# A change to a kernel

A Trainium2 kernel in raw Bass. Each change is traced through the code before it is run; then its result is given, and at the end why.

## The inputs

From the reference program:

~~~python
kernel_name = 'mk_xattn_ffn_d1_seqx_r2_9a55a3'
~~~

The reference program's inputs, by name, type and shape:

~~~text
x: float32 [2, 2048, 512]
ctx_1024: float32 [2, 77, 512]
L0_xattn_Wq: float32 [512, 512]
L0_xattn_bq: float32 [512]
L0_xattn_Wk: float32 [512, 512]
L0_xattn_bk: float32 [512]
L0_xattn_Wv: float32 [512, 512]
L0_xattn_bv: float32 [512]
L0_xattn_Wo: float32 [512, 512]
L0_xattn_bo: float32 [512]
L0_ffn_Wg: float32 [512, 2048]
L0_ffn_bg: float32 [2048]
L0_ffn_Wu: float32 [512, 2048]
L0_ffn_bu: float32 [2048]
L0_ffn_Wd: float32 [2048, 512]
L0_ffn_bd: float32 [512]
L0_ffn_Wq: float32 [512, 512]
L0_ffn_keys: float32 [4, 64, 2, 64]
L0_ffn_down_embed: float32 [2048, 512]
L0_ffn_up_embed: float32 [2048, 512]
~~~

## The kernel

This version passes the check below.

~~~python
from contextlib import ExitStack
import concourse.bass as bass
from concourse import mybir
B, T, D = 2, 2048, 512
S, NH, E = 77, 16, 32
F = 2048
NEXP, H, NK, TOP = 2048, 4, 64, 8
P = 128
EPS = 1e-5
KD = D // P
FB = F // P
EB = NEXP // P
ST = 512
TT = ST // P
NST = B * T // ST
HG = P // E
SW = HG * S
NS = NH * S
NC = -(-NS // P)
VW = 3 * E
NX = NEXP // NK
RING = 3
FIRST_RETRIEVAL = 7
LEAD = 9
ROWS = 3 * D
SLOT = 2 * ROWS
EH = 8
FAR = -3.0e38
def first_head(c):
    return (P * c) // S
def last_head(c):
    return min(NH - 1, (P * c + P - 1) // S)
class Engine:
    def __init__(self, engine, sem):
        self.engine, self.sem, self.count, self.seen = engine, sem, 0, {}
    def wait(self, *tokens):
        for t in tokens:
            if t is None:
                continue
            sem, value = t
            if self.seen.get(id(sem), 0) < value:
                self.seen[id(sem)] = value
                self.engine.wait_ge(sem, value)
    def do(self, make, *tokens):
        self.wait(*tokens)
        self.count += 1
        make(self.engine).then_inc(self.sem, 1)
        return (self.sem, self.count)
    def quiet(self, make, *tokens):
        self.wait(*tokens)
        make(self.engine)
    def last(self):
        return (self.sem, self.count) if self.count else None
class Dma:
    def __init__(self, sem):
        self.sem, self.count = sem, 0
    def start(self, eng, out, in_, *tokens):
        eng.wait(*tokens)
        self.count += 16
        eng.engine.dma_start(out, in_).then_inc(self.sem, 16)
        return (self.sem, self.count)
def program(nc, x, ctx_in, aWq, abq, aWk, abk, aWv, abv, aWo, abo,
            Wg, bg, Wu, bu, Wd, bd, rWq, rkeys, down, up, out):
    f32, f32r, bf16 = mybir.dt.float32, mybir.dt.float32r, mybir.dt.bfloat16
    ALU, ACT, AX = mybir.AluOpType, mybir.ActivationFunctionType, mybir.AxisListType
    stack = ExitStack()
    with stack:
        def sb(name, shape, dt=f32):
            return stack.enter_context(nc.sbuf_tensor(name, shape, dt))
        def sem(name):
            return stack.enter_context(nc.semaphore(name))
        PE, DVE = Engine(nc.tensor, sem("s_tensor")), Engine(nc.vector, sem("s_vector"))
        ACTE, POOL = Engine(nc.scalar, sem("s_scalar")), Engine(nc.gpsimd, sem("s_pool"))
        SP = Engine(nc.sync, None)
        def dma(name):
            return Dma(sem(name))
        bank = [stack.enter_context(nc.psum_tensor(f"bank{i}", [P, 512], f32)) for i in range(8)]
        bank_free = [[] for _ in range(8)]
        def f(ap):
            return ap.bitcast(f32)
        def take_bank(*banks):
            for b in banks:
                PE.wait(*bank_free[b])
                bank_free[b] = []
        def mm(o, l, r, first, final, loose=False):
            PE.quiet(lambda e: e.matmul(o, l, r, start=first, stop=final, skip_group_check=loose))
        def mm_end(o, l, r, first, final, *tokens, loose=False):
            return PE.do(lambda e: e.matmul(o, l, r, start=first, stop=final, skip_group_check=loose), *tokens)
        def three(o, lH, lL, rH, rL, first, final, loose=False):
            mm(o, lH, rH, first, False, loose=loose)
            mm(o, lH, rL, False, False, loose=loose)
            return mm_end(o, lL, rH, False, final, loose=loose)
        def flip(b, col, src, *tokens, rows=P, cols=P):
            return PE.do(lambda e: e.transpose(bank[b][0:cols, col:col + rows], src, ident[0:rows, 0:rows]),
                         *tokens)
        def part(src, high, low, *tokens, col=None):
            if col is None:
                th = ACTE.do(lambda e: e.activation(high, src, ACT.Copy), *tokens)
                tl = DVE.do(lambda e: e.tensor_tensor(low, src, f(high), ALU.subtract), th)
            else:
                th = ACTE.do(lambda e: e.activation(high, src, ACT.Identity, bias=col), *tokens)
                tl = DVE.do(lambda e: e.scalar_tensor_tensor(low, src, col, f(high), ALU.add, ALU.subtract), th)
            return th, tl
        kv_dram = nc.dram_tensor("kv_scratch", (B, P, 2 * NS + 2 * NC * VW), f32).ap()
        wq_dram = nc.dram_tensor("wq_scratch", (KD, P, 2, KD, P), f32).ap()
        wo_dram = nc.dram_tensor("wo_scratch", (P, 2 * KD * D), f32).ap()
        w2_dram = nc.dram_tensor("w2_scratch", (P, 2 * KD * D), f32).ap()
        mlp_dram = nc.dram_tensor("mlp_scratch", (FB, P, SLOT), f32).ap()
        exp_dram = nc.dram_tensor("expert_scratch", (EB, P, 4 * D), f32).ap()
        x1_dram = nc.dram_tensor("x1_scratch", (2, P, TT, D), f32).ap()
        ident = sb("ident", [P, P])
        bias_col = sb("bias_col", [P, 2 * KD + 2 * FB])
        bo_row, bd_row = sb("bo_row", [P, D]), sb("bd_row", [P, D])
        iota = sb("iota", [P, NK])
        rank_code = sb("rank_code", [P, TOP])
        t_id0 = POOL.do(lambda e: e.memset(ident[:, :], 0.0))
        t_id = POOL.do(lambda e: e.affine_select(out=ident[:, :], in_=ident[:, :], compare_op=ALU.not_equal,
                                                 fill=1.0, base=0, pattern=[[-1, P]], channel_multiplier=1), t_id0)
        POOL.do(lambda e: e.iota(iota[:, :], pattern=[[1, NK]], base=0, channel_multiplier=0,
                                 allow_small_or_imprecise_dtypes=True))
        POOL.do(lambda e: e.iota(rank_code[:, :], pattern=[[1, TOP]], base=-TOP, channel_multiplier=0,
                                 allow_small_or_imprecise_dtypes=True))
        early = ExitStack()
        def tmp(name, shape, dt=f32):
            return early.enter_context(nc.sbuf_tensor(name, shape, dt))
        d_const, d_kv, d_image = dma("s_const"), dma("s_kv"), dma("s_image")
        d_pieces, d_ctx, d_keys = dma("s_pieces"), dma("s_ctx"), dma("s_keys")
        mats = {"k": aWk, "v": aWv, "q": aWq, "o": aWo, "2": rWq}
        wraw = {n: tmp(f"raw_{n}", [P, KD, D]) for n in mats}
        d_mat = {n: dma(f"s_raw_{n}") for n in mats}
        braw = tmp("braw", [P, P])
        bv_row = tmp("bv_row", [P, D])
        craw = tmp("craw", [P, B, D])
        t_c = d_ctx.start(SP, craw[0:S, :, :], ctx_in.rearrange("b s d -> s b d"))
        t_mat = {"k": d_mat["k"].start(SP, wraw["k"][:, :, :], aWk.rearrange("(k p) n -> p k n", p=P))}
        nb = 2 * KD + 2 * FB
        at = 0
        for src, n in ((abq, KD), (abk, KD), (bg, FB), (bu, FB)):
            d_const.start(SP, braw[at:at + n, :], src.rearrange("(n p) -> n p", p=P))
            at += n
        for dst, src in ((bo_row, abo), (bd_row, bd), (bv_row, abv)):
            t_b = d_const.start(SP, dst[:, :], src.unsqueeze(0).to_broadcast([P, D]))
        for n in ("v", "q", "o", "2"):
            t_mat[n] = d_mat[n].start(SP, wraw[n][:, :, :], mats[n].rearrange("(k p) n -> p k n", p=P))
        kblk = tmp("kblk", [P, KD * P])
        keyT = tmp("keyT", [P, KD * P])
        rqT = tmp("rqT", [P, 2, KD * P])
        wkvT = tmp("wkvT", [P, 2, KD, D])
        cT = tmp("cT", [P, B, KD * S])
        vrow = tmp("vrow", [P, B, D])
        kbd = tmp("kbd", [P, NS])
        vexp = tmp("vexp", [P, NC * VW])
        kbdH, kbdL = tmp("kbdH", [P, NS], f32r), tmp("kbdL", [P, NS], f32r)
        vexH, vexL = tmp("vexH", [P, NC * VW], f32r), tmp("vexL", [P, NC * VW], f32r)
        imgH, imgL = tmp("imgH", [P, KD, D], f32r), tmp("imgL", [P, KD, D], f32r)
        t_kz = DVE.do(lambda e: e.memset(kblk[:, :], 0.0))
        t_f = flip(7, 0, braw[0:nb, :], t_b, t_id, rows=nb, cols=P)
        t_bias = DVE.do(lambda e: e.tensor_copy(bias_col[:, :], bank[7][:, 0:nb]), t_f)
        bank_free[7] = [t_bias]
        bq_c = [bias_col[:, k:k + 1] for k in range(KD)]
        bk_c = [bias_col[:, KD + k:KD + k + 1] for k in range(KD)]
        bg_c = [bias_col[:, 2 * KD + k:2 * KD + k + 1] for k in range(FB)]
        bu_c = [bias_col[:, 2 * KD + FB + k:2 * KD + FB + k + 1] for k in range(FB)]
        for q in range(KD):
            for r in range(2):
                p_, h = (2 * q + r) // H, (2 * q + r) % H
                t_kp = d_keys.start(SP, kblk[r * NK:(r + 1) * NK, q * P + r * NK:q * P + (r + 1) * NK],
                                    rkeys[h, :, p_, :], t_kz)
        for w, n in enumerate(("k", "v")):
            for k in range(KD):
                take_bank(k)
                for r in range(KD):
                    t_f = flip(k, r * P, wraw[n][:, r, k * P:(k + 1) * P], t_mat[n])
                if k % 2:
                    t_w = ACTE.do(lambda e: e.activation(wkvT[:, w, k, :], bank[k][:, :], ACT.Copy), t_f)
                else:
                    t_w = t_w0 = DVE.do(lambda e: e.tensor_copy(wkvT[:, w, k, :], bank[k][:, :]), t_f)
                bank_free[k] = [t_w]
            t_wT = [t_w, t_w0]
        for b_ in range(B):
            take_bank(4)
            for k in range(KD):
                t_f = flip(4, k * S, craw[0:S, b_, k * P:(k + 1) * P], t_c, rows=S, cols=P)
            t_cT = DVE.do(lambda e: e.tensor_copy(cT[:, b_, :], bank[4][:, 0:KD * S]), t_f)
            bank_free[4] = [t_cT]
            c3 = cT[:, b_, :].rearrange("p (k n) -> p k n", k=KD)
            take_bank(5)
            PE.wait(*t_wT)
            for k in range(KD):
                t_v = mm_end(bank[5][0:S, :], c3[:, k, :], wkvT[:, 1, k, :], k == 0, k == KD - 1, t_cT)
            t_v = DVE.do(lambda e: e.tensor_tensor(vrow[0:S, b_, :], bank[5][0:S, :], bv_row[0:S, :], ALU.add), t_v, t_b)
            bank_free[5] = [t_v]
            t_z = DVE.do(lambda e: e.memset(vexp[:, :], 0.0), ACTE.last())
            for h in range(NH):
                r = h * S
                while r < (h + 1) * S:
                    c = r // P
                    n = min((h + 1) * S, (c + 1) * P) - r
                    col = c * VW + (h - first_head(c)) * E
                    t_p = d_pieces.start(SP, vexp[r - c * P:r - c * P + n, col:col + E],
                                         vrow[r - h * S:r - h * S + n, b_, h * E:(h + 1) * E], t_v, t_z)
                    r += n
            t_k0 = DVE.do(lambda e: e.memset(kbd[:, :], 0.0), ACTE.last())
            for g in range(KD):
                b = 6 + g % 2
                take_bank(b)
                for k in range(KD):
                    t_k = mm_end(bank[b][:, 0:S], wkvT[:, 0, k, g * P:(g + 1) * P], c3[:, k, :], k == 0, k == KD - 1)
                for r in range(HG):
                    rows = slice(r * E, (r + 1) * E)
                    col = g * SW + r * S
                    t_kb = DVE.do(lambda e: e.tensor_scalar(
                        kbd[rows, col:col + S], bank[b][rows, 0:S], bk_c[g][rows, :], None, ALU.add), t_k, t_k0)
                bank_free[b] = [t_kb]
            t_saved = (d_kv.sem, d_kv.count) if b_ else None
            DVE.wait(t_saved)
            th, tl = part(kbd[:, :], kbdH[:, :], kbdL[:, :], t_kb, t_saved)
            o = 0
            for src in (kbdH, kbdL):
                d_kv.start(SP, kv_dram[b_, :, o:o + NS], f(src[:, :]), th, tl)
                o += NS
            th, tl = part(vexp[:, :], vexH[:, :], vexL[:, :], t_p)
            for src in (vexH, vexL):
                t_kv_saved = d_kv.start(SP, kv_dram[b_, :, o:o + NC * VW], f(src[:, :]), th, tl)
                o += NC * VW
        take_bank(4)
        for q in range(KD):
            t_f = flip(4, q * P, kblk[:, q * P:(q + 1) * P], t_kp)
        t_keyT = DVE.do(lambda e: e.tensor_copy(keyT[:, :], bank[4][:, :]), t_f)
        bank_free[4] = [t_keyT]
        t_image = None
        for n in ("q", "o", "2"):
            DVE.wait(t_image)
            ACTE.wait(t_image)
            for k in range(KD):
                b = k
                take_bank(b)
                if n != "2":
                    for r in range(KD):
                        t_f = flip(b, r * P, wraw[n][:, r, k * P:(k + 1) * P], t_mat[n])
                else:
                    bb = 4 + k % 2
                    take_bank(bb)
                    for q in range(KD):
                        t_f = flip(bb, q * P, wraw[n][:, k, q * P:(q + 1) * P], t_mat[n])
                    t_r = DVE.do(lambda e: e.tensor_copy(rqT[:, k % 2, :], bank[bb][:, :]), t_f)
                    bank_free[bb] = [t_r]
                    for q in range(KD):
                        c = slice(q * P, (q + 1) * P)
                        t_f = mm_end(bank[b][:, c], rqT[:, k % 2, c], keyT[:, c], True, True, t_r, t_keyT)
                th, tl = part(bank[b][:, :], imgH[:, k, :], imgL[:, k, :], t_f)
                bank_free[b] = [th, tl]
            for i, src in enumerate((imgH, imgL)):
                if n == "q":
                    for g in range(KD):
                        t_image = d_image.start(SP, wq_dram[g, :, i, :, :], f(src[:, :, g * P:(g + 1) * P]), th, tl)
                else:
                    dst = wo_dram if n == "o" else w2_dram
                    t_image = d_image.start(SP, dst[:, i * KD * D:(i + 1) * KD * D],
                                            f(src[:, :, :]).rearrange("p k n -> p (k n)"), th, tl)
        everyone = [PE.last(), DVE.last(), ACTE.last(), POOL.last(), t_image, t_kv_saved]
        for e in (PE, DVE, ACTE, POOL, SP):
            e.wait(*everyone)
        early.close()
        ring = [sb(f"ring{i}", [P, SLOT], f32r) for i in range(RING)]
        raw = [sb(f"raw{i}", [P, D]) for i in range(2)]
        keysH, keysL = sb("keysH", [P, NS], f32r), sb("keysL", [P, NS], f32r)
        valsH, valsL = sb("valsH", [P, NC * VW], f32r), sb("valsL", [P, NC * VW], f32r)
        xt = sb("xt", [P, TT, D])
        zTs = [(sb(f"zT{i}H", [P, KD, ST], f32r), sb(f"zT{i}L", [P, KD, ST], f32r)) for i in range(2)]
        wide = sb("wide", [P, 2 * KD * ST], f32r)
        qH = wide[:, 0:KD * ST].rearrange("p (k t) -> p k t", k=KD)
        qL = wide[:, KD * ST:2 * KD * ST].rearrange("p (k t) -> p k t", k=KD)
        narrow = sb("narrow", [P, 2 * EH * P], f32r)
        eH = narrow[:, 0:EH * P].rearrange("p (c t) -> p c t", c=EH)
        eL = narrow[:, EH * P:2 * EH * P].rearrange("p (c t) -> p c t", c=EH)
        plain = sb("plain", [P, NC * P + D])
        probs = plain[:, 0:NC * P]
        att = plain[:, NC * P:NC * P + D]
        sims3 = sb("sims3", [P, D])
        sims = [plain[:, t * D:(t + 1) * D] for t in range(TT - 1)] + [sims3[:, :]]
        zn = sb("zn", [P, D])
        result = [sb(f"result{i}", [P, D]) for i in range(2)] + raw
        gate = [sb(f"gate{i}", [P, ST]) for i in range(2)]
        hidH = [sb(f"hid{i}H", [P, ST], f32r) for i in range(2)]
        hidL = [sb(f"hid{i}L", [P, ST], f32r) for i in range(2)]
        dense = [sb(f"dense{i}", [P, TT * P]) for i in range(2)]
        kept = [sb(f"kept{i}", [P, TT * P], bf16) for i in range(H)]
        spreadV, spreadG = sb("spreadV", [P, TT * P]), sb("spreadG", [P, TT * P])
        firsts = [sb(f"firsts{i}", [P, TT, H * NX]) for i in range(2)]
        seconds = [sb(f"seconds{i}", [P, TT, H * NK]) for i in range(2)]
        counts = [sb(f"counts{i}", [P, TT, H * NX], bf16) for i in range(2)]
        codes = [sb(f"codes{i}", [P, TT, H * NK], bf16) for i in range(2)]
        clamps = sb("clamps", [P, 2, TT])
        stats = sb("stats", [P, 2, 6])
        mv = sb("mv", [P, TT, 2])
        std, rstd = sb("std", [P, TT]), sb("rstd", [P, TT])
        mx, den, rden = (sb(n, [P, NH]) for n in ("mx", "den", "rden"))
        HT, HC = H * TOP, H * TOP * TOP
        top = sb("top", [P, 2 * HT])
        index = sb("index", [P, 2 * HT], mybir.dt.uint32)
        index_f = sb("index_f", [P, 2 * HT])
        cand = sb("cand", [P, HC])
        left = sb("left", [P, HC])
        weight = sb("weight", [P, HC])
        best, count, row, beyond = (sb(n, [P, HT]) for n in ("best", "count", "row", "beyond"))
        total, inv = sb("total", [P, H]), sb("inv", [P, H])
        onehot = sb("onehot", [P, H * TOP * NK], bf16)
        NB = FB + EB
        MLP, EXPERT = 0, 1
        pairs = [(kind, j) for j in range(FB) for kind in (MLP, EXPERT)]
        lead = [(MLP, j) for j in range(LEAD)]
        for j in range(EB):
            lead += [(EXPERT, j)] + ([(MLP, j + LEAD)] if j + LEAD < FB else [])
        order = lead + pairs * (NST - 1)
        d_ring = [dma(f"s_ring{i}") for i in range(RING)]
        d_save = [dma(f"s_save{i}") for i in range(RING)]
        d_raw = [dma(f"s_raw{i}") for i in range(2)]
        slot_ready, slot_free, t_written, made = {}, [None] * RING, {}, {}
        raw_free, raw_sent, raw_used = [[], []], [], [0]
        raw_order = []
        for kind, m in lead:
            cols = slice(m * P, (m + 1) * P)
            if kind == MLP:
                for W in (Wg, Wu):
                    raw_order.append((lambda r: r[:, :].rearrange("p (k n) -> p k n", k=KD),
                                      W[:, cols].rearrange("(k p) n -> p k n", p=P)))
            for W in (Wd,) if kind == MLP else (down, up):
                raw_order.append((lambda r: r[:, :], W[cols, :]))
        def send_raw():
            n = len(raw_sent)
            if n < len(raw_order):
                dst, src = raw_order[n]
                raw_sent.append(d_raw[n % 2].start(SP, dst(raw[n % 2]), src, *raw_free[n % 2]))
        def make_slot(n):
            s = n % RING
            mlp, j = order[n][0] == MLP, order[n][1]
            words = 3 * D if mlp else 2 * D
            tokens = []
            for c in range(3 if mlp else 2):
                r = raw_used[0]
                raw_used[0] += 1
                hi = ring[s][:, c * D:(c + 1) * D]
                lo = ring[s][:, words + c * D:words + (c + 1) * D]
                free = [slot_free[s], made.get(n - RING)]
                DVE.wait(*free)
                if not mlp and c == 0:
                    b = 6 + j % 2
                    take_bank(b)
                    for k in range(KD):
                        t_f = flip(b, k * P, raw[r % 2][:, k * P:(k + 1) * P], raw_sent[r])
                    th, tl = part(bank[b][:, :], hi, lo, t_f, *free)
                    bank_free[b] = [th, tl]
                    raw_free[r % 2] = [t_f]
                else:
                    th, tl = part(raw[r % 2][:, :], hi, lo, raw_sent[r], *free)
                    raw_free[r % 2] = [th, tl]
                tokens += [th, tl]
                send_raw()
            slot_ready[n] = tokens
            dst = mlp_dram[j] if mlp else exp_dram[j]
            t_written[order[n]] = made[n] = d_save[s].start(SP, dst, f(ring[s][:, 0:2 * words]), *tokens)
        def fill_slot(n):
            if n >= NB * NST:
                return
            if n < NB:
                make_slot(n)
                return
            s = n % RING
            mlp, j = order[n][0] == MLP, order[n][1]
            src = mlp_dram[j] if mlp else exp_dram[j]
            slot_ready[n] = [d_ring[s].start(SP, f(ring[s][:, 0:(6 if mlp else 4) * D]), src,
                                             slot_free[s], t_written[order[n]], made.get(n - RING))]
        x_v = x.rearrange("b (s t p) d -> (b s) p t d", t=TT, p=P)
        out_v = out.rearrange("b (s t p) d -> (b s) p t d", t=TT, p=P)
        d_x, d_x1 = dma("s_x"), dma("s_x1")
        d_wq = [dma(f"s_wq{i}") for i in range(2)]
        d_wide = dma("s_wide")
        d_res = [dma(f"s_res{i}") for i in range(TT)]
        d_out = [dma(f"s_out{i}") for i in range(TT)]
        x_sent, x1_saved, retrieved, spread_done = {}, {}, {}, {}
        stats_used, zn_used = [[], []], [None, None]
        def statistics(t, *tokens):
            ts = DVE.do(lambda e: e.bn_stats(stats[:, t % 2, :], xt[:, t, :]), *tokens, *stats_used[t % 2])
            tm = DVE.do(lambda e: e.bn_aggr(mv[:, t, :], stats[:, t % 2, :]), ts, zn_used[0])
            stats_used[t % 2] = [tm]
            return tm
        def normalise(zT, tm, t_z, row, t_row):
            te = DVE.do(lambda e: e.tensor_scalar(std[:, :], mv[:, :, 1], EPS, None, ALU.add), tm, zn_used[0])
            tq = ACTE.do(lambda e: e.activation(std[:, :], std[:, :], ACT.Sqrt), te)
            yield
            t_std = DVE.do(lambda e: e.reciprocal(rstd[:, :], std[:, :]), tq)
            def centre(t):
                tz = zn_used[0] = DVE.do(lambda e: e.tensor_scalar(
                    zn[:, :], xt[:, t, :], mv[:, t, 0:1], rstd[:, t:t + 1], ALU.subtract, ALU.mult), t_std, zn_used[1])
                t_row.append(POOL.do(lambda e: e.tensor_tensor(xt[:, t, :], xt[:, t, :], row[:, :], ALU.add), tz))
                return tz
            tz = centre(0)
            yield
            for t in range(TT):
                b = 6 + t % 2
                take_bank(b)
                for k in range(KD):
                    zn_used[1] = flip(b, k * P, zn[:, k * P:(k + 1) * P], tz)
                tok = slice(t * P, (t + 1) * P)
                src = bank[b][:, :].rearrange("p (k t) -> p k t", k=KD)
                th, tl = part(src, zT[0][:, :, tok], zT[1][:, :, tok], zn_used[1])
                bank_free[b] = [th, tl]
                t_z.append([th, tl])
                if t + 1 < TT:
                    tz = centre(t + 1)
                yield
        def send_x(i):
            x_sent[i] = d_x.start(SP, xt[:, :, :], x_v[i], x1_saved.get(i - 1), zn_used[0])
        def attention(i):
            zT = zTs[i % 2]
            t_x = x_sent.pop(i)
            if i % (NST // B) == 0:
                o = 0
                for dst, n in ((keysH, NS), (keysL, NS), (valsH, NC * VW), (valsL, NC * VW)):
                    d_kv.start(SP, f(dst[:, :]), kv_dram[i // (NST // B), :, o:o + n], PE.last())
                    o += n
            t_kv = (d_kv.sem, d_kv.count)
            def send_wq(g):
                c = (g % 2) * 2 * KD * P
                return d_wq[g % 2].start(SP, f(narrow[:, c:c + 2 * KD * P]),
                                         wq_dram[g].rearrange("p a k n -> p (a k n)"), PE.last())
            t_wq = {g: send_wq(g) for g in range(2)}
            yield
            for t in range(TT):
                tm = statistics(t, t_x)
                yield
            t_bo, t_z = [], []
            for _ in normalise(zT, tm, t_z, bo_row, t_bo):
                yield
            t_z = t_z[-1]
            for g in range(KD):
                b = 6 + g % 2
                take_bank(b)
                PE.wait(*t_z, t_wq[g])
                c = (g % 2) * 2 * KD * P
                for k in range(KD):
                    w = narrow[:, c + k * P:c + (k + 1) * P]
                    w_ = narrow[:, c + (KD + k) * P:c + (KD + k + 1) * P]
                    t_q = three(bank[b][:, :], w, w_, zT[0][:, k, :], zT[1][:, k, :], k == 0, k == KD - 1)
                th, tl = part(bank[b][:, :], qH[:, g, :], qL[:, g, :], t_q, col=bq_c[g])
                bank_free[b] = [th, tl]
                t_qs = [th, tl]
                if g + 2 < KD:
                    t_wq[g + 2] = send_wq(g + 2)
                yield
            t_pad = DVE.do(lambda e: e.memset(probs[:, NS:NC * P], 0.0))
            def scores(t, half):
                tok = slice(t * P, (t + 1) * P)
                for g in (2 * half, 2 * half + 1):
                    b = 6 + g % 2
                    take_bank(b)
                    PE.wait(*t_qs, t_kv)
                    c = slice(g * SW, (g + 1) * SW)
                    t_s = three(bank[b][:, 0:SW], qH[:, g, tok], qL[:, g, tok], keysH[:, c], keysL[:, c], True, True)
                    v = bank[b][:, 0:SW].rearrange("p (h s) -> p h s", h=HG)
                    hs = slice(g * HG, (g + 1) * HG)
                    pv = probs[:, c].rearrange("p (h s) -> p h s", h=HG)
                    t_m = DVE.do(lambda e: e.tensor_reduce(mx[:, hs], v, AX.X, ALU.max), t_s)
                    t_d = DVE.do(lambda e: e.tensor_tensor(
                        pv, v, mx[:, hs].unsqueeze(2).to_broadcast([P, HG, S]), ALU.subtract), t_m)
                    bank_free[b] = [t_d]
                if not half:
                    return None
                t_e = ACTE.do(lambda e: e.activation(probs[:, 0:NS], probs[:, 0:NS], ACT.Exp, scale=E ** -0.5), t_d)
                t_n = DVE.do(lambda e: e.tensor_reduce(den[:, :], probs[:, 0:NS].rearrange("p (h s) -> p h s", h=NH),
                                                       AX.X, ALU.add), t_e)
                t_r = DVE.do(lambda e: e.reciprocal(rden[:, :], den[:, :]), t_n)
                return t_e, t_r
            def turn_probs(c0, c1, t_e, banks):
                for b, lo in zip(banks, range(c0, c1, 4)):
                    hi = min(lo + 4, c1)
                    take_bank(b)
                    for c in range(lo, hi):
                        t_f = flip(b, (c - lo) * P, probs[:, c * P:(c + 1) * P], t_e, t_pad)
                    ap = lambda z: z[:, lo - c0:hi - c0, :].rearrange("p c t -> p (c t)")
                    th, tl = part(bank[b][:, 0:(hi - lo) * P], ap(eH), ap(eL), t_f)
                    bank_free[b] = [th, tl]
                return [th, tl]
            def products(c0, c1, b, t_parts):
                PE.wait(*t_parts)
                for c in range(c0, c1):
                    h0, h1 = first_head(c), last_head(c)
                    w = (h1 - h0 + 1) * E
                    t_o = three(bank[b][:, h0 * E:h0 * E + w], eH[:, c - c0, :], eL[:, c - c0, :],
                                valsH[:, c * VW:c * VW + w], valsL[:, c * VW:c * VW + w],
                                c == 0, c == NC - 1, loose=True)
                return t_o
            t_o3 = []
            for t in range(TT):
                tok = slice(t * P, (t + 1) * P)
                scores(t, 0)
                yield
                t_e, t_r = scores(t, 1)
                if t == TT - 1:
                    t_w = d_wide.start(SP, f(wide[:, :]), wo_dram, PE.last())
                yield
                yield
                parts_ = turn_probs(0, EH, t_e, (6, 7))
                yield
                take_bank(6)
                products(0, EH, 6, parts_)
                parts_ = turn_probs(EH, NC, t_e, (7,))
                yield
                t_o = products(EH, NC, 6, parts_)
                t_a = DVE.do(lambda e: e.tensor_tensor(
                    att.rearrange("p (h e) -> p h e", h=NH), bank[6][:, :].rearrange("p (h e) -> p h e", h=NH),
                    rden[:, :].unsqueeze(2).to_broadcast([P, NH, E]), ALU.mult), t_o, t_r)
                bank_free[6] = [t_a]
                yield
                take_bank(7)
                for k in range(KD):
                    t_f = flip(7, k * P, att[:, k * P:(k + 1) * P], t_a)
                th, tl = part(bank[7][:, :].rearrange("p (k t) -> p k t", k=KD), zT[0][:, :, tok], zT[1][:, :, tok], t_f)
                bank_free[7] = [th, tl]
                t_o3.append([th, tl])
                yield
            for t in range(TT):
                tok = slice(t * P, (t + 1) * P)
                b = 6 + t % 2
                take_bank(b)
                PE.wait(*t_o3[t], t_w)
                for k in range(KD):
                    t_y = three(bank[b][:, :], zT[0][:, k, tok], zT[1][:, k, tok], wide[:, k * D:(k + 1) * D],
                                wide[:, (KD + k) * D:(KD + k + 1) * D], k == 0, k == KD - 1)
                t_x1 = DVE.do(lambda e: e.tensor_tensor(xt[:, t, :], bank[b][:, :], xt[:, t, :], ALU.add), t_y, t_bo[t])
                bank_free[b] = [t_x1]
                tm = statistics(t, t_x1)
                yield
            t_w = d_wide.start(SP, f(wide[:, :]), w2_dram, PE.last())
            t_z2, t_bd = [], []
            for _ in normalise(zT, tm, t_z2, bd_row, t_bd):
                yield
            t_sim = []
            for t in range(TT):
                tok = slice(t * P, (t + 1) * P)
                b = 6 + t % 2
                take_bank(b)
                PE.wait(*t_z2[t], t_w)
                for k in range(KD):
                    t_y = three(bank[b][:, :], zT[0][:, k, tok], zT[1][:, k, tok], wide[:, k * D:(k + 1) * D],
                                wide[:, (KD + k) * D:(KD + k + 1) * D], k == 0, k == KD - 1)
                t_c = ACTE.do(lambda e: e.activation(sims[t], bank[b][:, :], ACT.Copy), t_y)
                bank_free[b] = [t_c]
                t_sim.append(t_c)
                yield
            x1_saved[i] = d_x1.start(SP, x1_dram[i % 2], xt[:, :, :], *t_bd)
            attended[i] = (t_sim, t_z2)
        attended = {}
        def retrieval(i, t):
            V = DVE.do
            i_ = i % 2
            first, second = firsts[i_][:, t, :], seconds[i_][:, t, :]
            code, row_n = codes[i_][:, t, :], counts[i_][:, t, :]
            t_sim = attended[i][0][t]
            sim = sims[t].rearrange("p (g n) -> p g n", g=2 * H)
            top3 = top[:, :].rearrange("p (g n) -> p g n", g=2 * H)
            for g in range(2 * H):
                t1 = V(lambda e: e.max(top3[:, g, :], sim[:, g, :]), t_sim)
                t1 = V(lambda e: e.max_index(index[:, g * TOP:(g + 1) * TOP], top3[:, g, :], sim[:, g, :]), t1)
                if g % 4 == 3:
                    yield
            t1 = V(lambda e: e.tensor_copy(index_f[:, :], index[:, :]), t1)
            t5 = V(lambda e: e.tensor_tensor(
                first.rearrange("p (h n) -> p h n", h=H), sim[:, 0:H, 0:NX],
                top3[:, 0:H, 0:1].to_broadcast([P, H, NX]), ALU.subtract), t1, *spread_done.get(i - 2, []))
            t5 = V(lambda e: e.tensor_tensor(
                second.rearrange("p (h n) -> p h n", h=H), sim[:, H:2 * H, :],
                top3[:, H:2 * H, 0:1].to_broadcast([P, H, NK]), ALU.subtract), t5)
            c4 = cand[:, :].rearrange("p (h a b) -> p h a b", h=H, a=TOP)
            for h in range(H):
                t2 = V(lambda e: e.tensor_tensor(
                    c4[:, h, :, :], top3[:, h, :].unsqueeze(2).to_broadcast([P, TOP, TOP]),
                    top3[:, H + h, :].unsqueeze(1).to_broadcast([P, TOP, TOP]), ALU.add), t1)
            c2 = cand[:, :].rearrange("p (h n) -> p h n", h=H)
            l2 = left[:, :].rearrange("p (h n) -> p h n", h=H)
            b2 = best[:, :].rearrange("p (h n) -> p h n", h=H)
            for h in range(H):
                t3 = V(lambda e: e.max(b2[:, h, :], c2[:, h, :]), t2)
                t3 = V(lambda e: e.match_replace(l2[:, h, :], b2[:, h, :], c2[:, h, :], FAR), t3)
                if h == 1:
                    yield
            t4 = V(lambda e: e.tensor_tensor(weight[:, :].rearrange("p (h n) -> p h n", h=H), c2,
                                             b2[:, :, 0:1].to_broadcast([P, H, TOP * TOP]), ALU.subtract), t3)
            t4 = ACTE.do(lambda e: e.activation(weight[:, :], weight[:, :], ACT.Exp), t4)
            ta = ACTE.do(lambda e: e.activation(first, first, ACT.Exp), t5)
            tb = ACTE.do(lambda e: e.activation(second, second, ACT.Exp), t5)
            yield
            t3 = V(lambda e: e.tensor_tensor(left[:, :], left[:, :], cand[:, :], ALU.is_lt), t3)
            t_n = V(lambda e: e.tensor_reduce(count[:, :], left[:, :].rearrange("p (r n) -> p r n", n=TOP), AX.X, ALU.add), t3)
            oh = onehot[:, 0:H * TOP * NX].rearrange("p (h r i) -> p h r i", h=H, r=TOP)
            for h in range(H):
                t9 = V(lambda e: e.tensor_tensor(
                    oh[:, h], iota[:, 0:NX].unsqueeze(1).to_broadcast([P, TOP, NX]),
                    index_f[:, h * TOP:(h + 1) * TOP].unsqueeze(2).to_broadcast([P, TOP, NX]), ALU.is_equal), t1)
            yield
            of = onehot[:, 0:H * TOP * NX].rearrange("p (m i) -> p m i", i=NX)
            t9 = V(lambda e: e.tensor_tensor(of, of, count[:, :].unsqueeze(2).to_broadcast([P, HT, NX]), ALU.mult), t9, t_n)
            t9 = fold(oh, NX, row_n, t9)
            yield
            t4 = V(lambda e: e.tensor_tensor(weight[:, :], weight[:, :], left[:, :], ALU.mult), t4, t3)
            t4 = V(lambda e: e.tensor_reduce(row[:, :], weight[:, :].rearrange("p (r n) -> p r n", n=TOP), AX.X, ALU.add), t4)
            t6 = V(lambda e: e.tensor_reduce(total[:, :], row[:, :].rearrange("p (h n) -> p h n", h=H), AX.X, ALU.add), t4)
            t6 = V(lambda e: e.reciprocal(inv[:, :], total[:, :]), t6)
            t8 = V(lambda e: e.tensor_tensor(first.rearrange("p (h n) -> p h n", h=H), first.rearrange("p (h n) -> p h n", h=H),
                                             inv[:, :].unsqueeze(2).to_broadcast([P, H, NX]), ALU.mult), ta, t6)
            t7 = V(lambda e: e.scalar_tensor_tensor(beyond[:, :], index_f[:, 0:HT], float(NX), row[:, :],
                                                    ALU.is_ge, ALU.mult), t6)
            b3 = beyond[:, :].rearrange("p (h n) -> p h n", h=H)
            t7 = V(lambda e: e.tensor_tensor(b3, b3, inv[:, :].unsqueeze(2).to_broadcast([P, H, TOP]), ALU.mult), t7)
            t7 = V(lambda e: e.tensor_reduce(clamps[:, i_, t:t + 1], beyond[:, :], AX.X, ALU.add), t7)
            yield
            oh = onehot[:, :].rearrange("p (h r i) -> p h r i", h=H, r=TOP)
            for h in range(H):
                tc = V(lambda e: e.tensor_tensor(
                    oh[:, h], iota[:, :].unsqueeze(1).to_broadcast([P, TOP, NK]),
                    index_f[:, HT + h * TOP:HT + (h + 1) * TOP].unsqueeze(2).to_broadcast([P, TOP, NK]), ALU.is_equal), t9)
                if h % 2:
                    yield
            for h in range(H):
                tc = V(lambda e: e.tensor_tensor(
                    oh[:, h], oh[:, h], rank_code[:, :].unsqueeze(2).to_broadcast([P, TOP, NK]), ALU.mult), tc)
                if h % 2:
                    yield
            tc = fold(oh, NK, code, tc)
            tc = V(lambda e: e.tensor_scalar(code, code, float(TOP), None, ALU.add), tc)
            retrieved[i] = retrieved.get(i, []) + [tc, t8, t7, tb]
            yield
        def fold(oh, n, dst, token):
            for m in (4, 2):
                token = DVE.do(lambda e: e.tensor_tensor(
                    oh[:, :, 0:m, :].rearrange("p h r i -> p h (r i)"), oh[:, :, 0:m, :].rearrange("p h r i -> p h (r i)"),
                    oh[:, :, m:2 * m, :].rearrange("p h r i -> p h (r i)"), ALU.add), token)
            return DVE.do(lambda e: e.tensor_tensor(dst.rearrange("p (h i) -> p h i", h=H),
                                                    oh[:, :, 0, :], oh[:, :, 1, :], ALU.add), token)
        dense_ready, dense_free = {}, [None, None]
        kept_free = [None] * H
        IB = P // NK
        def spread(i, eb):
            i_ = i % 2
            d4 = dense[eb % 2][:, :].rearrange("p (t i j) -> p t i j", t=TT, i=IB)
            def by_first(a, h):
                o = h * NX + eb * IB
                return a[i_][:, :, o:o + IB].unsqueeze(3).to_broadcast([P, TT, IB, NK])
            def by_second(a, h):
                return a[i_][:, :, h * NK:(h + 1) * NK].unsqueeze(2).to_broadcast([P, TT, IB, NK])
            def shaped(a):
                return a[:, :].rearrange("p (t i j) -> p t i j", t=TT, i=IB)
            kp = POOL.last()
            for h in range(H):
                k4 = shaped(kept[h])
                k = DVE.do(lambda e: e.tensor_tensor(k4, by_second(codes, h), by_first(counts, h), ALU.is_lt),
                           *retrieved[i], kept_free[h])
                yield
                if h == 0:
                    v4 = shaped(spreadV)
                    k = DVE.do(lambda e: e.tensor_tensor(v4, k4, by_first(firsts, h), ALU.mult), k)
                    kept_free[h] = k
                    yield
                    k = k0 = DVE.do(lambda e: e.tensor_tensor(d4, v4, by_second(seconds, h), ALU.mult), k, dense_free[eb % 2])
                    if eb == EB - 1:
                        last = d4[:, :, IB - 1, NK - 1]
                        k0 = DVE.do(lambda e: e.tensor_tensor(last, last, clamps[:, i_, :], ALU.add), k)
                    yield
                else:
                    g4 = shaped(spreadG)
                    kp = POOL.do(lambda e: e.tensor_tensor(g4, k4, by_first(firsts, h), ALU.mult), k, kp)
                    kept_free[h] = kp
                    kp = POOL.do(lambda e: e.tensor_tensor(g4, g4, by_second(seconds, h), ALU.mult), kp)
                    kp = POOL.do(lambda e: e.tensor_tensor(d4, d4, g4, ALU.add), kp, k0)
            dense_ready[i, eb] = kp
            if eb == EB - 1:
                spread_done[i] = [kp, DVE.last()]
        def all_weights():
            for i in range(NST):
                for eb in range(EB):
                    while experts_done[0] < i * EB + eb - 1 or len(retrieved.get(i, [])) < 4 * TT:
                        yield
                    for _ in spread(i, eb):
                        yield
        def background():
            for t in range(TT):
                yield from retrieval(0, t)
            for i in range(1, NST):
                yield from attention(i)
                for t in range(TT):
                    yield from retrieval(i, t)
                    if t == 0 and i + 1 < NST:
                        send_x(i + 1)
                while current[0] < i:
                    yield
        for _ in range(2):
            send_raw()
        send_x(0)
        for n in range(RING):
            fill_slot(n)
        for _ in attention(0):
            pass
        send_x(1)
        def project(i, n, m, wH, wL, ready):
            nb_ = n % NB
            if nb_ == 0:
                take_bank(*range(TT))
            PE.wait(*ready)
            for t in range(TT):
                tok = slice(t * P, (t + 1) * P)
                k = three(bank[t][:, :], hidH[m][:, tok], hidL[m][:, tok], wH, wL, nb_ == 0, nb_ == NB - 1)
            slot_free[n % RING] = k
            fill_slot(n + RING)
            if nb_ == NB - 1:
                finish(i, k)
        def send_back(i):
            for t in range(TT):
                t_back[t] = d_res[t].start(SP, result[t][:, :], x1_dram[i % 2, :, t, :], x1_saved[i],
                                           (d_out[t].sem, d_out[t].count), *(raw_free[t - 2] if t >= 2 else ()))
        def finish(i, k):
            for t in range(TT):
                r = result[t]
                t_r = DVE.do(lambda e: e.tensor_tensor(r[:, :], bank[t][:, :], r[:, :], ALU.add), k, t_back[t])
                bank_free[t] = [t_r]
                d_out[t].start(SP, out_v[i][:, t, :], r[:, :], t_r)
        t_back = [None] * TT
        experts_done, current = [0], [0]
        weights, beside = all_weights(), background()
        def aside(n, quarter):
            next(weights, None)
            for _ in range(2 if n < FIRST_RETRIEVAL or (n < NB and quarter == 0) else 1):
                next(beside, None)
        later = None
        for n in range(NST * NB):
            i, nb_ = n // NB, n % NB
            kind, j = order[n]
            m = n % 2
            zT = zTs[i % 2]
            w = ring[n % RING]
            if nb_ == 0:
                current[0] = i
                while i not in attended:
                    next(beside)
                PE.wait(*(tok for z in attended[i][1] for tok in z))
            if nb_ == NB - 1:
                send_back(i)
            take_bank(4)
            PE.wait(*slot_ready.pop(n))
            words = (3 if kind == MLP else 2) * D
            for k in range(KD):
                c = k * P
                t_g0 = three(bank[4][:, :], w[:, c:c + P], w[:, words + c:words + c + P],
                             zT[0][:, k, :], zT[1][:, k, :], k == 0, k == KD - 1)
            if kind == MLP:
                t_s = ACTE.do(lambda e: e.activation(gate[m][:, :], bank[4][:, :], ACT.Silu, bias=bg_c[j]), t_g0)
                aside(n, 0)
                take_bank(5)
                for k in range(KD):
                    c = D + k * P
                    t_g = three(bank[5][:, :], w[:, c:c + P], w[:, words + c:words + c + P],
                                zT[0][:, k, :], zT[1][:, k, :], k == 0, k == KD - 1)
                t_h = DVE.do(lambda e: e.scalar_tensor_tensor(gate[m][:, :], bank[5][:, :], bu_c[j], gate[m][:, :],
                                                              ALU.add, ALU.mult), t_g, t_s)
            else:
                t_s = ACTE.do(lambda e: e.activation(gate[m][:, :], bank[4][:, :], ACT.Silu), t_g0)
                aside(n, 0)
                while (i, j) not in dense_ready:
                    next(weights)
                take_bank(5)
                for t in range(TT):
                    t_g = flip(5, t * P, dense[j % 2][:, t * P:(t + 1) * P], dense_ready[i, j])
                dense_free[j % 2] = t_g
                experts_done[0] += 1
                t_h = DVE.do(lambda e: e.tensor_tensor(gate[m][:, :], bank[5][:, :], gate[m][:, :], ALU.mult), t_g, t_s)
            bank_free[4], bank_free[5] = [t_s], [t_h]
            ready = part(gate[m][:, :], hidH[m][:, :], hidL[m][:, :], t_h)
            aside(n, 1)
            if later:
                project(*later)
            aside(n, 2)
            o = words - D
            later = (i, n, m, w[:, o:o + D], w[:, words + o:words + o + D], ready)
            aside(n, 3)
        project(*later)
        for d in (*d_out, *d_save, d_kv, d_image, d_x1):
            SP.wait((d.sem, d.count))
_INS = ["x", "ctx_1024", "L0_xattn_Wq", "L0_xattn_bq", "L0_xattn_Wk", "L0_xattn_bk", "L0_xattn_Wv", "L0_xattn_bv",
        "L0_xattn_Wo", "L0_xattn_bo", "L0_ffn_Wg", "L0_ffn_bg", "L0_ffn_Wu", "L0_ffn_bu", "L0_ffn_Wd", "L0_ffn_bd",
        "L0_ffn_Wq", "L0_ffn_keys", "L0_ffn_down_embed", "L0_ffn_up_embed"]
def kernel(**inputs):
    import numpy as np
    import concourse.bacc as bacc
    from concourse.bass_utils import run_bass_kernel_spmd
    nc = bacc.Bacc("TRN2", target_bir_lowering=False, num_devices=1)
    arrays, args = {}, []
    for name in _INS:
        a = np.ascontiguousarray(inputs[name])
        arrays[f"in_{name}"] = a
        args.append(nc.dram_tensor(f"in_{name}", a.shape, mybir.dt.from_np(a.dtype), kind="ExternalInput").ap())
    args.append(nc.dram_tensor("out_0", (B, T, D), mybir.dt.float32, kind="ExternalOutput").ap())
    program(nc, *args)
    r = run_bass_kernel_spmd(nc, [arrays], core_ids=[0])
    return r.results[0]["out_0"]
~~~

## The check

Each version is built for the chip and then run in the instruction-level simulator with its race detector on. The run must end, and the outputs must be finite and agree with the reference within bounds. A version can fail by a data race, a semaphore race, a deadlock, NaN or inf, wrong values, a read of memory that it has not written, or a refusal by the build. The simulator fills memory that was never written with NaN and refuses most reads of bytes that still belong to an earlier tile.

## Change 1, to the kernel above

~~~diff
--- before.py
+++ after.py
@@ -20,7 +20,7 @@
 VW = 3 * E
 NX = NEXP // NK
 RING = 3
-FIRST_RETRIEVAL = 7
+ATT_PACE, RET_PACE = 0.66, 1.35
 LEAD = 9
 ROWS = 3 * D
 SLOT = 2 * ROWS
@@ -345,7 +345,7 @@
                 free = [slot_free[s], made.get(n - RING)]
                 DVE.wait(*free)
                 if not mlp and c == 0:
-                    b = 6 + j % 2
+                    b = 5
                     take_bank(b)
                     for k in range(KD):
                         t_f = flip(b, k * P, raw[r % 2][:, k * P:(k + 1) * P], raw_sent[r])
@@ -560,11 +560,13 @@
             t_sim = attended[i][0][t]
             sim = sims[t].rearrange("p (g n) -> p g n", g=2 * H)
             top3 = top[:, :].rearrange("p (g n) -> p g n", g=2 * H)
-            for g in range(2 * H):
-                t1 = V(lambda e: e.max(top3[:, g, :], sim[:, g, :]), t_sim)
-                t1 = V(lambda e: e.max_index(index[:, g * TOP:(g + 1) * TOP], top3[:, g, :], sim[:, g, :]), t1)
-                if g % 4 == 3:
-                    yield
+            for half in range(2):
+                gs = range(half * H, (half + 1) * H)
+                for g in gs:
+                    t1 = V(lambda e: e.max(top3[:, g, :], sim[:, g, :]), t_sim)
+                for g in gs:
+                    t1 = V(lambda e: e.max_index(index[:, g * TOP:(g + 1) * TOP], top3[:, g, :], sim[:, g, :]), t1)
+                yield
             t1 = V(lambda e: e.tensor_copy(index_f[:, :], index[:, :]), t1)
             t5 = V(lambda e: e.tensor_tensor(
                 first.rearrange("p (h n) -> p h n", h=H), sim[:, 0:H, 0:NX],
@@ -582,9 +584,9 @@
             b2 = best[:, :].rearrange("p (h n) -> p h n", h=H)
             for h in range(H):
                 t3 = V(lambda e: e.max(b2[:, h, :], c2[:, h, :]), t2)
+            yield
+            for h in range(H):
                 t3 = V(lambda e: e.match_replace(l2[:, h, :], b2[:, h, :], c2[:, h, :], FAR), t3)
-                if h == 1:
-                    yield
             t4 = V(lambda e: e.tensor_tensor(weight[:, :].rearrange("p (h n) -> p h n", h=H), c2,
                                              b2[:, :, 0:1].to_broadcast([P, H, TOP * TOP]), ALU.subtract), t3)
             t4 = ACTE.do(lambda e: e.activation(weight[:, :], weight[:, :], ACT.Exp), t4)
@@ -685,15 +687,18 @@
                         yield
         def background():
             for t in range(TT):
-                yield from retrieval(0, t)
+                for _ in retrieval(0, t):
+                    yield 0.5
             for i in range(1, NST):
-                yield from attention(i)
+                for _ in attention(i):
+                    yield ATT_PACE
                 for t in range(TT):
-                    yield from retrieval(i, t)
+                    for _ in retrieval(i, t):
+                        yield 1.0 if i == 1 else RET_PACE
                     if t == 0 and i + 1 < NST:
                         send_x(i + 1)
                 while current[0] < i:
-                    yield
+                    yield 1.0
         for _ in range(2):
             send_raw()
         send_x(0)
@@ -725,12 +730,13 @@
                 bank_free[t] = [t_r]
                 d_out[t].start(SP, out_v[i][:, t, :], r[:, :], t_r)
         t_back = [None] * TT
-        experts_done, current = [0], [0]
+        experts_done, current, spent = [0], [0], [0.0]
         weights, beside = all_weights(), background()
-        def aside(n, quarter):
+        def aside():
             next(weights, None)
-            for _ in range(2 if n < FIRST_RETRIEVAL or (n < NB and quarter == 0) else 1):
-                next(beside, None)
+            spent[0] -= 1.0
+            while spent[0] < 0.0:
+                spent[0] += next(beside, 1.0)
         later = None
         for n in range(NST * NB):
             i, nb_ = n // NB, n % NB
@@ -754,7 +760,7 @@
                              zT[0][:, k, :], zT[1][:, k, :], k == 0, k == KD - 1)
             if kind == MLP:
                 t_s = ACTE.do(lambda e: e.activation(gate[m][:, :], bank[4][:, :], ACT.Silu, bias=bg_c[j]), t_g0)
-                aside(n, 0)
+                aside()
                 take_bank(5)
                 for k in range(KD):
                     c = D + k * P
@@ -764,7 +770,7 @@
                                                               ALU.add, ALU.mult), t_g, t_s)
             else:
                 t_s = ACTE.do(lambda e: e.activation(gate[m][:, :], bank[4][:, :], ACT.Silu), t_g0)
-                aside(n, 0)
+                aside()
                 while (i, j) not in dense_ready:
                     next(weights)
                 take_bank(5)
@@ -775,13 +781,13 @@
                 t_h = DVE.do(lambda e: e.tensor_tensor(gate[m][:, :], bank[5][:, :], gate[m][:, :], ALU.mult), t_g, t_s)
             bank_free[4], bank_free[5] = [t_s], [t_h]
             ready = part(gate[m][:, :], hidH[m][:, :], hidL[m][:, :], t_h)
-            aside(n, 1)
+            aside()
             if later:
                 project(*later)
-            aside(n, 2)
+            aside()
             o = words - D
             later = (i, n, m, w[:, o:o + D], w[:, words + o:words + o + D], ready)
-            aside(n, 3)
+            aside()
         project(*later)
         for d in (*d_out, *d_save, d_kv, d_image, d_x1):
             SP.wait((d.sem, d.count))
~~~

### Trace

1. Hunks in order.
   - Constants: `FIRST_RETRIEVAL` gives way to `ATT_PACE, RET_PACE = 0.66, 1.35`.
   - `make_slot`: expert transposes move from PSUM banks 6/7 to bank 5.
   - `retrieval`, first part: per half, four `max` into `top`, then four `max_index` into `index`, then one yield.
   - `retrieval`, second part: four `max` into `best`, a yield, then four `match_replace` into `left`.
   - `background`: yields become costs.
   - `aside`: it takes no arguments and spends one unit per call through `spent`; all five call sites change.

2. Names. The only reader of `FIRST_RETRIEVAL` was the old `aside`. The diff rewrites both first-quarter calls and the three later ones, so no `aside(n, …)` remains. `spent` is bound next to `experts_done` before the loop. `yield 1.0 if i == 1 else RET_PACE` yields the chosen number. An exhausted `beside` returns 1.0, which raises `spent` to at least 0, so `aside` ends.

3. Bank 5: can a flip land on live data? `make_slot` is reached from the three initial `fill_slot` calls and from `project`. The initial slots are MLP (the first nine of `lead`), so they do no transpose. In the main loop, `bank_free[4], bank_free[5] = [t_s], [t_h]` runs before `project(*later)`. `take_bank(5)` in `make_slot` therefore makes PE wait for this iteration's `t_h`, the DVE read that ends bank 5's use. Only DVE reads that bank in the main loop; ACT reads bank 4.

4. After the flips, `part(bank[b][:, :], hi, lo, t_f, *free)` has ACT read bank 5, and DVE reads it only after `th`. The two never read it together, which matters because the Trainium skill's PSUM page makes even two concurrent reads of one bank and quadrant a collision. `bank_free[5] = [th, tl]` is then taken by the next iteration's `take_bank(5)`. If `project` makes an MLP slot, the list keeps `[t_h]`. Both paths are covered.

5. Is an accumulation open in bank 5 then? The MLP group ends with `k == KD - 1`, and the expert case writes only finished transposes. Both are complete before `project`, so a new transpose's clearing of written bits loses no partial sum. The flip is fp32, 128 by 128, four to the 2 KiB bank, as before. The move also keeps these flips out of bank 6, where attention's `products` accumulates across a yield.

6. Could the new PE wait form a cycle? Flips wait on `t_h` and a raw DMA, both issued earlier. Every token handed to `do`, `quiet` or `start` comes from an instruction already emitted. Emission order is thus a valid order for all queues, and no device deadlock can follow from reordering generator steps.

7. The Python loop is another matter: `while (i, j) not in dense_ready: next(weights)` never ends if `retrieved[i]` lacks 16 tokens, since it does not advance `beside`. Step counts are needed. One `retrieval` yields 2+1+1+1+1+1+2+2+1 = 12 times, so four tiles take 48 resumptions. The old form also gave 12.

8. Block 0: cost 0.5 means -1, -0.5, 0, so two resumptions per `aside` and eight per `n`. After n = 5 that is 48, and `retrieved[0]` has its 16 tokens. The first expert is n = 9. `all_weights` needs `experts_done >= eb - 1`, which holds at each expert, so the forced loop ends.

9. `attention` yields 1 + 4 + 6 + 4 + 28 + 4 + 6 + 4 = 57 times, costing 37.6. For i = 1: 24 + 37.6 + 48 = 109.6 units, against 32 × 4 = 128 in block 0. For i = 2 to 7: 37.6 + 64.8 = 102.4 from the start of block i-1, again below 128. A carry of at most 1.35 does not matter. Both `attended[i]` and `retrieved[i]` are complete before expert 0 of block i, so no endless loop is met.

10. `max` and `max_index`: the first `max_index` waits on `t1` from the fourth `max`. DVE's count then covers the three earlier ones, as the tensor-core page of the Trainium skill calls the Vector queue strict FIFO. Later `max_index` wait on the previous one, and the second half writes disjoint columns. `tensor_copy(index_f…)` waits on the last `max_index`, whose count covers the first half too. No read-after-write lacks a semaphore.

11. `best` and `left`: each `max` waits `t2`, the last of the four `cand` adds. The first `match_replace` waits the last `max`, so all of `best` is present; the `weight` subtraction waits the last `match_replace`. What runs during the yield? Only spread or main-loop work, which touches neither `best`, `cand` nor `left`; attention stands behind retrieval in the same generator.

12. Does the new pace bring attention into main-loop buffers too early? `while current[0] < i` still holds attention(i+1) until block i. Its `zTs[(i+1) % 2]` was last read by block i-1 matmuls, already on PE. Its writes wait on later PE flips, and matmuls complete in order.

13. The `x1_dram[(i+1) % 2]` save comes about 37 asides into block i. `finish(i-1)` runs between the second and third aside of that block, with DVE waiting on `t_back`. The save waits `t_bd`, which waits later DVE work, so the old DMA read has landed.

14. `firsts`/`seconds` reuse: `*spread_done.get(i - 2, [])` needs the entry to exist when retrieval(i) is traced. Spread(i-2, 15) is emitted before the last expert of block i-2, and retrieval(i) starts in block i-1. `counts` and `codes` are written later on the DVE queue behind that wait.

15. `send_x(i + 1)` still follows the first retrieval tile and waits `x1_saved` of block i, so `xt` is not overwritten early. `raw` as result storage is used at n = 31, after the last `make_slot` (slot 31, filled within project of 28).

16. Weighing: the riskiest new access is the expert transpose into bank 5, closed by `bank_free[4], bank_free[5] = [t_s], [t_h]` ahead of `project`, and by `[th, tl]` afterwards. The pace budget is the other risk, with 109.6 of 128 at worst. Arithmetic is unchanged. The forecast is that the version passes.

Verdict before the run: it passes the check (chance of passing: 93 in 100).

### Result

The version passed the check.

## Why change 1 passed

A near version failed with a data race:

~~~text
PsumBankConflict: PSUM bank conflict (core 0): Activation READ(bank6) and the earlier PE WRITE(bank6) both use PSUM bank 6, partitions 0-31, and nothing orders them: the earlier instruction is PE instruction #1193 and engine Activation is only synchronized with PE instructions through #1187.
Prior Instruction I-3233 :  PE Matmult out=[dt.float32@bank6_set+448:[[512, 128], [1, 64]]] in=[dt.float32r@valsH_set+864:[[960, 128], [1, 64]], dt.float32r@narrow_set+1152:[[2048, 128], [1, 128]]] start_tensor_calc=False stop_tensor_calc=True tile_size=(128, 128) tile_position=(0, 0)  update:S[s_tensor]++1
[cut]
~~~

From that version to this one:

~~~diff
--- before.py
+++ after.py
@@ -346,5 +346,5 @@
                 DVE.wait(*free)
                 if not mlp and c == 0:
-                    b = 6 + j % 2
+                    b = 5
                     take_bank(b)
                     for k in range(KD):
~~~

The fragile place is `products(0, EH, 6, parts_)`: it leaves an unfinished sum in bank 6 across a `yield`. `take_bank(6)` has already emptied `bank_free[6]`, so a slot flip arriving there finds no wait, and the later `products(EH, NC, 6, parts_)` takes no bank.

With `b = 6 + j % 2` the pace hits that gap. By hand count, attention(1) starts at n = 6. After the second aside of n = 11 (22 asides at 0.66) it stands at its 34th yield, which is tile 2's gap. `project` then fills slot 13, expert 2, so bank 6.

The message fits: offset 448, width 64 and the stop flag mark chunk 9's last product. The six products of chunks 8 and 9 after #1187 end at #1193. The Activation read is likely the `part` in `make_slot`. The flips would also overwrite the partial sum.

`b = 5` keeps the slot out of bank 6. `bank_free[4], bank_free[5] = [t_s], [t_h]` precedes `project`, and the slot's own `[th, tl]` guards the next use.

The old kernel also had `b = 6 + j % 2`. Its counted pace met the gap at a project that makes a slot only at n = 13, where slot 15 is expert 3 and uses bank 7. The rule is the message's, and the PSUM page of the Trainium skill agrees.

On a chip. No chip run of this version is shown, and a pass in the simulator leaves that open.

The trace in hindsight. The forecast was right. Steps 3 to 5 decided it. Step 5 names the sum that "accumulates across a yield" in bank 6, the near version's fault, though the trace did not count whether the old bank choice would meet that gap under the new pace. The budget recounts: 57 yields at 0.66 give 37.6, and the totals 109.6 and 102.4 stay under 128. The pass settles, for the simulator, the doubts about the endless loop, the `max` and `max_index` order, and the early save to `x1_dram`. No step rested on a left-out line.

To carry over. When a change re-paces interleaved generators, list every PSUM bank whose accumulation stays open across a yield, and check that no code run in that gap can take the same bank from an emptied free list.
